# Moving the low-half subtractions of attention from VectorE to GpSimd, with narrower probability evacuation

A Trainium2 kernel in raw Bass, reviewed for correctness before it was run.

## The reference

~~~python
import numpy as np
import jax
import jax.numpy as jnp
def _softmax(x, axis=-1):
    return jax.nn.softmax(x, axis=axis)
def _gelu(x):
    return jax.nn.gelu(x, approximate=True)
def _silu(x):
    return jax.nn.silu(x)
def _sigmoid(x):
    return jax.nn.sigmoid(x)
def _layernorm(x, axis=-1, eps=1e-05):
    m = jnp.mean(x, axis=axis, keepdims=True)
    v = jnp.var(x, axis=axis, keepdims=True)
    return (x - m) / jnp.sqrt(v + eps)
def _scatter_add(tgt, idx, src, axis=0):
    return tgt.at[idx].add(src)
def _segment_sum(src, seg, n):
    return jax.ops.segment_sum(src, seg, n)
kernel_name = 'mk_macaron_d1_jaxref_r4_75b678'
def setup_inputs(seed: int=0):
    np.random.seed(seed)
    _w = jnp.asarray
    def _L0_attn_setup():
        import jax, jax.numpy as jnp
        import numpy as np
        D_MODEL = 256
        D_K = 256
        B = 4
        T = 512
        key = jax.random.key(seed)
        k_x, k_q, k_k, k_v = jax.random.split(key, 4)
        s = 1.0 / np.sqrt(D_MODEL)
        return {'x': jax.random.normal(k_x, (B, T, D_MODEL), dtype=jnp.float32), 'Wq': jax.random.normal(k_q, (D_MODEL, D_K), dtype=jnp.float32) * s, 'Wk': jax.random.normal(k_k, (D_MODEL, D_K), dtype=jnp.float32) * s, 'Wv': jax.random.normal(k_v, (D_MODEL, D_K), dtype=jnp.float32) * s}
    _L0_attn_in = _L0_attn_setup()
    def _L0_ffn_setup():
        import jax, jax.numpy as jnp
        import numpy as np
        BLOCK = 16
        _GRID = jnp.array([0.0, 0.5, 1.0, 1.5, 2.0, 3.0, 4.0, 6.0], dtype=jnp.float32)
        _MID = jnp.array([0.25, 0.75, 1.25, 1.75, 2.5, 3.5, 5.0], dtype=jnp.float32)
        def fp4_quant_dequant(x):
            shape = x.shape
            xb = x.reshape(shape[:-1] + (shape[-1] // BLOCK, BLOCK))
            scale = jnp.max(jnp.abs(xb), axis=-1, keepdims=True) / 6.0
            scale = jnp.maximum(scale, jnp.float32(1e-12))
            xn = xb / scale
            idx = jnp.searchsorted(_MID, jnp.abs(xn))
            q = _GRID[idx] * jnp.sign(xn) * scale
            return q.reshape(shape)
        def fp4_linear(x, w):
            xq = fp4_quant_dequant(x)
            wq = fp4_quant_dequant(w)
            return jnp.einsum('bsk,nk->bsn', xq, wq)
        key = jax.random.key(seed)
        k1, k2, k3, k4 = jax.random.split(key, 4)
        H, I = (256, 704)
        x = jax.random.normal(k1, (4, 1024, H), dtype=jnp.float32)
        w_gate = jax.random.normal(k2, (I, H), dtype=jnp.float32) * 0.02
        w_up = jax.random.normal(k3, (I, H), dtype=jnp.float32) * 0.02
        w_down = jax.random.normal(k4, (H, I), dtype=jnp.float32) * 0.02
        return {'x': x, 'w_gate': w_gate, 'w_up': w_up, 'w_down': w_down}
    _L0_ffn_in = _L0_ffn_setup()
    _d = {'L0_attn_x': _L0_attn_in['x'], 'L0_attn_Wq': _L0_attn_in['Wq'], 'L0_attn_Wk': _L0_attn_in['Wk'], 'L0_attn_Wv': _L0_attn_in['Wv'], 'L0_ffn_w_gate': _L0_ffn_in['w_gate'], 'L0_ffn_w_up': _L0_ffn_in['w_up'], 'L0_ffn_w_down': _L0_ffn_in['w_down']}
    _x0 = _d['L0_attn_x']
    _d['L0_attn_x'] = jax.random.normal(jax.random.fold_in(jax.random.key(seed), 1), (4, 2048, 256), dtype=_x0.dtype)
    del _x0
    return _d
def reference(L0_attn_x, L0_attn_Wq, L0_attn_Wk, L0_attn_Wv, L0_ffn_w_gate, L0_ffn_w_up, L0_ffn_w_down):
    def _L0_attn_ref(x, Wq, Wk, Wv):
        import jax, jax.numpy as jnp
        import numpy as np
        D_MODEL = 256
        D_K = 256
        B = 4
        T = 512
        Q = jnp.einsum('btd,dk->btk', x, Wq)
        K = jnp.einsum('btd,dk->btk', x, Wk)
        V = jnp.einsum('btd,dk->btk', x, Wv)
        scale = 1.0 / jnp.sqrt(jnp.asarray(D_K, dtype=x.dtype))
        scores = jnp.einsum('bqk,bsk->bqs', Q, K) * scale
        t = scores.shape[1]
        causal = jnp.triu(jnp.ones((t, t), dtype=bool), k=1)
        scores = jnp.where(causal[None, :, :], jnp.asarray(-jnp.inf, dtype=scores.dtype), scores)
        weights = jax.nn.softmax(scores, axis=-1)
        return jnp.einsum('bqs,bsk->bqk', weights, V)
    def _L0_ffn_ref(x, w_gate, w_up, w_down):
        import jax, jax.numpy as jnp
        import numpy as np
        BLOCK = 16
        _GRID = jnp.array([0.0, 0.5, 1.0, 1.5, 2.0, 3.0, 4.0, 6.0], dtype=jnp.float32)
        _MID = jnp.array([0.25, 0.75, 1.25, 1.75, 2.5, 3.5, 5.0], dtype=jnp.float32)
        def fp4_quant_dequant(x):
            shape = x.shape
            xb = x.reshape(shape[:-1] + (shape[-1] // BLOCK, BLOCK))
            scale = jnp.max(jnp.abs(xb), axis=-1, keepdims=True) / 6.0
            scale = jnp.maximum(scale, jnp.float32(1e-12))
            xn = xb / scale
            idx = jnp.searchsorted(_MID, jnp.abs(xn))
            q = _GRID[idx] * jnp.sign(xn) * scale
            return q.reshape(shape)
        def fp4_linear(x, w):
            xq = fp4_quant_dequant(x)
            wq = fp4_quant_dequant(w)
            return jnp.einsum('bsk,nk->bsn', xq, wq)
        gate = fp4_linear(x, w_gate)
        y = fp4_linear(x, w_up)
        h = jax.nn.silu(gate) * y
        return fp4_linear(h, w_down)
    x = L0_attn_x
    x = x + 0.5 * _L0_ffn_ref(_layernorm(x, axis=-1), L0_ffn_w_gate, L0_ffn_w_up, L0_ffn_w_down)
    x = x + _L0_attn_ref(_layernorm(x, axis=-1), L0_attn_Wq, L0_attn_Wk, L0_attn_Wv)
    x = x + 0.5 * _L0_ffn_ref(_layernorm(x, axis=-1), L0_ffn_w_gate, L0_ffn_w_up, L0_ffn_w_down)
    return x
_drawn_inputs = setup_inputs
def setup_inputs(seed=0):
    import zlib
    import numpy as np
    out = dict(_drawn_inputs(seed))
    spreads = {}
    factors = {}
    for name, (base, spread) in spreads.items():
        noise = np.random.default_rng([zlib.crc32(name.encode()), seed]).standard_normal(out[name].shape)
        drawn = base * np.exp(spread * noise) if base else spread * noise
        out[name] = jnp.asarray(drawn.astype(out[name].dtype))
    for name, factor in factors.items():
        out[name] = (out[name] * factor).astype(out[name].dtype)
    return out
~~~

## The kernel before

This version passed the check below.

Parts that the change does not touch are left out, as marked.

~~~python
import concourse.bass as bass
from concourse import mybir
from contextlib import ExitStack
def macaron_block_kernel(nc, x_in, wq_in, wk_in, wv_in, wg_in, wu_in, wd_in, out):
    f32, f16, bf16, i32 = mybir.dt.float32, mybir.dt.float16, mybir.dt.bfloat16, mybir.dt.int32
    ALU, ACT, AX = mybir.AluOpType, mybir.ActivationFunctionType, mybir.AxisListType
    RMAX = bass.bass_isa.ReduceOp.max
    P = 128
    B, T, D = x_in.shape
    F = wg_in.shape[0]
    NT = B * T // P
    TB = T // P
    NP = NT // 2
    BL = 16
    XB, HB = D // BL, F // BL
    KT = D // P
    FT, FR = F // P, F % P
    WR = 8
    WP = F // WR
    GT = 4
    NG = TB // GT
    GW = GT * P
    HF = F // 2
    LN_EPS = 1e-5
    SCALE_MIN = 1e-12
    SIXTH = 1.0 / 6.0
    Z_DOWN = D ** -0.5
    NUDGE = 1.0 + 3.0 * 2.0 ** -23
    MAGIC = 2.0 ** 22
    MAGIC_MIN = 1.25 * MAGIC
    SPLIT9 = 2.0 ** 15 + 1.0
    EXP_BITS = 0x7F800000
    INV_BITS = 0x7F000000
    X_UP, H_UP, W_UP = 2.0 ** 10, 2.0 ** 12, 2.0 ** 13
    assert Z_DOWN == 2.0 ** -4
    H_INV_BITS = INV_BITS + (12 << 23) - 2 ** 31
    Y_UP = 2.0 ** 6
    P_LN = 15.0 * 0.6931471805599453
    NEG = -3.0e38
    W_MIN, M_MIN = 2.0 ** -100, 2.0 ** -60
    ATTENTION = -1
    PHASES = (0, ATTENTION, NP)
    GU_ORDER = [(m, kt, pl) for m in range(2) for kt in range(KT) for pl in range(2)]
    WD_HI, WD_LO, WD_MIX, WD_HI_SHIFTED = 0, FT, 2 * FT, 2 * FT + 2
    WD_COLS = [(0, P * m) for m in range(FT)] + [(1, P * m) for m in range(FT)] + [(0, P * FT), (1, P * FT)] + [
        (0, FR + P * m) for m in range(FT)]
    DN_EV = -(-len(WD_COLS) // 4)
    DN_BANKS = (0, 1, 2, 3, 5)
    assert DN_EV == len(DN_BANKS)
    DOWN_STEPS = [(m, w + m) for m in range(FT) for w in (WD_HI, WD_LO)] + [(FT, WD_MIX), (FT, WD_MIX + 1)] + [
        (FT + 1 + m, WD_HI_SHIFTED + m) for m in range(FT)]
    ctx = ExitStack()
    with ctx:
        def sb(name, shape, dt):
            return ctx.enter_context(nc.sbuf_tensor(name, shape, dt))
        def sem(name):
            return ctx.enter_context(nc.semaphore(name))
# ... lines 58 to 74 left out
        C_G, C_U, C_D, C_V, C_M = range(5)
        ARENA = 30208
# ... lines 77 to 107 left out
        NS = TB // GT + 1
# ... lines 109 to 155 left out
        FW = F + FR
        phl = [carve(2 * WR * D, f16) for _ in range(2)] + [carve(2 * 2 * FW, f16)]
        NBW = [WR * XB, WR * XB, 2 * HB]
# ... lines 159 to 170 left out
        ps = ctx.enter_context(nc.psum_tensor("ps", [P, 8, 512], f32))
# ... lines 172 to 203 left out
        h_tr, h_T, d_mm, h_fc, d_ev, res = sem("h_transposed"), sem("h_T_ready"), sem("down_product"), sem("res_factor"), sem("down_evacuated"), sem("res_added")
        z_bn, z_stat, z_ve, z_rs, z_ru, z_z, z_hi, z_lo = (
            sem("z_" + n) for n in ("bn", "stats", "var_eps", "rstd", "rstd_up", "z", "hi", "lo"))
        aux_mm, aux_hi, aux_lo = sem("aux_product"), sem("aux_hi"), sem("aux_lo")
        s_mm, s_mask, s_cmax, s_max, s_bias = (sem(n) for n in ("scores", "scores_masked", "chunk_max", "scores_max", "exp_bias"))
        p_exp, p_hi, p_lo = sem("exp_done"), sem("prob_hi"), sem("prob_lo")
        t_full, t_read, pv_chunk = sem("blocks_transposed"), sem("blocks_read"), sem("pv_chunk")
        o_rec, o_fac, o_add = sem("rowsum_inverse"), sem("out_factor"), sem("attention_added")
        keys_copied = sem("keys_copied")
        stored = sem("stored")
        def blocks(v, tiles, n):
            return v.rearrange("p (t j b) -> p t b j", t=tiles, j=BL)
        def w_views(m):
            if m < 2:
                src = raw[m][0:WP, :].rearrange("p (r b j) -> p r b j", r=WR, j=BL)
                hl = phl[m][0:WP, :].rearrange("p (l r j b) -> p l r b j", l=2, r=WR, j=BL)
            else:
                src = raw[2].rearrange("p (t b j) -> p t b j", t=2, j=BL)
                hl = phl[2].rearrange("p (l t f) -> p l t f", l=2, t=2)[:, :, :, 0:F].rearrange(
                    "p l t (j b) -> p l t b j", j=BL)
            return src, hl[:, 0], hl[:, 1]
        def col(v, c, rows=P):
            return v[0:rows, c:c + 1]
        FIRST, END = 2, TB + 2
        def has_scores(s, last):
            return not (last and s >= TB)
        def has_next(s, last):
            return not (last and s // GT >= NG - 1)
        def has_z(s, last):
            return not (last and s // GT >= NG - 2)
        def n_chunks(i):
            return i % TB // GT + 1
        def chunks_before(i):
            return sum(n_chunks(k) for k in range(i))
        def slot_fills(s, last):
            p = [("p", c) for c in range(n_chunks(s - 2))] if s >= 2 else []
            z = [("z", k) for k in range(KT)] if s % GT == 0 and has_next(s, last) else []
            return p[:2] + z + p[2:]
        def aux_first(s):
            return s % GT != 0
        NCHUNK = chunks_before(TB)
        NFILL = sum(len(slot_fills(s, False)) for s in range(FIRST, END))
        assert NFILL % 2 == 0 and NCHUNK % 2 == 0
        def fills_before(b, s, last):
            if s < FIRST:
                return KT + sum(len(slot_fills(k, last)) for k in range(s))
            return b * NFILL + (2 * KT + sum(len(slot_fills(k, last)) for k in range(FIRST, s)))
        def fill_of(b, s, last, what):
            return fills_before(b, s, last) + slot_fills(s, last).index(what)
        def bank_of(s, last, what):
            return fill_of(0, s, last, what) % 2
        def score_base(i):
            return 0 if i % 2 == 0 else NG - n_chunks(i)
        def key_slot(c, i):
            return NS - 1 if c == 0 and i % TB < GT else c
        def next_slot(s):
            nxt = s % TB // GT + 1
            return (NS - 1, 0) if nxt == NG else (nxt, nxt % 2)
        x_dram = x_in.rearrange("b (t p) d -> b p t d", p=P)
        o_dram = out.rearrange("b (t p) d -> b p t d", p=P)
        block = ctx.enter_context(nc.Block())
        @block.sync
        def _(sp):
# ... lines 267 to 270 left out
            for n, (dst, src) in enumerate(((wq_raw, wq_in), (wk_raw, wk_in), (wv_raw, wv_in))):
                sp.dma_start(dst.rearrange("p (t k) -> p t k", t=KT),
                             src.rearrange("(t p) k -> p t k", p=P)).then_inc(ld_w[3 + n], 16)
            for b in range(B):
                sp.dma_start(x_sb[:, b * TB * D:(b + 1) * TB * D].rearrange("p (t d) -> p t d", d=D),
                             x_dram[b]).then_inc(ld_x[b], 16)
            if ATTENTION in PHASES:
                for b in range(B):
                    sp.wait_ge(aux_lo, (4 * b + 1) * GT)
                    if b:
                        sp.wait_ge(pv_chunk, b * NCHUNK)
                    for k in range(KT):
                        sp.dma_start(zT[:, k, :, 0:GW], zT[:, k, :, (NS - 1) * GW:NS * GW]).then_inc(keys_copied, 16)
                    sp.dma_start(vs[:, 0:GT, :, :], vs[:, (NS - 1) * GT:NS * GT, :, :]).then_inc(keys_copied, 16)
            for b in range(B):
                sp.wait_ge(res, NT + (b + 1) * TB + RES0)
                sp.dma_start(o_dram[b], x_sb[:, b * TB * D:(b + 1) * TB * D].rearrange("p (t d) -> p t d", d=D)
                             ).then_inc(stored, 16)
# ... lines 289 to 299 left out
        def pool_x_scale(q):
            g = nc.gpsimd
            g.wait_ge(x_rin, q + 1)
            g.tensor_tensor(blocks(xy, 2, XB), blocks(xz, 2, XB),
                            xri.rearrange("p (t b) -> p t b", t=2).unsqueeze(3).to_broadcast([P, 2, XB, BL]),
                            ALU.mult).then_inc(x_y, 1)
            g.tensor_scalar(xsp, xam, -X_UP / Z_DOWN * SIXTH, -X_UP * SCALE_MIN, ALU.mult, ALU.min).then_inc(x_sp, 1)
            g.wait_ge(x_sp, q + 1)
            g.tensor_tensor(xsa, xsp, split9[:, 0:2 * XB], ALU.mult).then_inc(x_sa, 1)
            g.wait_ge(x_sa, q + 1)
            g.tensor_tensor(xsd, xsa, xsp, ALU.subtract).then_inc(x_sd, 1)
            g.wait_ge(x_sd, q + 1)
            g.tensor_tensor(xsh, xsa, xsd, ALU.subtract).then_inc(x_sh, 1)
            g.wait_ge(x_sh, q + 1)
            g.tensor_tensor(xsl, xsp, xsh, ALU.subtract).then_inc(x_sl, 1)
        def pool_h(n, u, w):
            g = nc.gpsimd
            g.wait_ge(h_rin, n + 1)
            g.tensor_tensor(blocks(hy[u], 1, HB), blocks(h[u], 1, HB),
# ... lines 319 to 324 left out
            g.wait_ge(h_sa, n + 1)
            g.tensor_tensor(hsd[u], hsa[u], hsp[u], ALU.subtract).then_inc(h_sd, 1)
            g.wait_ge(h_sd, n + 1)
            g.tensor_tensor(hsh[u], hsa[u], hsd[u], ALU.subtract).then_inc(h_sh, 1)
            g.wait_ge(h_sh, n + 1)
            g.tensor_tensor(hsl[u], hsp[u], hsh[u], ALU.subtract).then_inc(h_sl, 1)
            if not isinstance(n, int) or n >= 4:
                g.wait_ge(d_ev, n - 3)
            g.tensor_tensor(hfc[w], hpw[u], cst[:, C_D:C_D + 1], ALU.mult).then_inc(h_fc, 1)
        def pool_res(n, u, tile):
            if isinstance(n, int):
                nc.gpsimd.wait_ge(d_ev, n + 1)
            xs = x_sb[:, bass.ds(tile * D, D)]
            nc.gpsimd.tensor_tensor(xs, xs, hr[u], ALU.add).then_inc(res, 1)
        def pool_z_rstd(g):
            nc.gpsimd.wait_ge(z_stat, g + 1)
            nc.gpsimd.tensor_tensor(zve, zmv.rearrange("p (t c) -> p t c", c=2)[:, :, 1], eps_col[:, 0:GT],
                                    ALU.add).then_inc(z_ve, 1)
            nc.gpsimd.wait_ge(z_ve, g + 1)
            nc.gpsimd.tensor_tensor(zrs, zve, half_neg[:], ALU.pow).then_inc(z_rs, 1)
            nc.gpsimd.wait_ge(z_rs, g + 1)
            nc.gpsimd.tensor_tensor(zru, zrs, x_up[:], ALU.mult).then_inc(z_ru, 1)
        def pool_pair(gp, p, odd, start=None, x23=True, x1=True):
            pool_h(2 * gp, 0, 2 * odd)
            if start is None:
                pool_res(2 * gp - 4, 0, p * 2 - 4)
            if x23:
                pool_x_scale(gp + 2)
            pool_h(2 * gp + 1, 1, 2 * odd + 1)
            if x1:
                pool_x_rstd(gp + 3)
            if start is None:
                pool_res(2 * gp - 3, 1, p * 2 - 3)
        @block.gpsimd
        def _(pool):
            g = nc.gpsimd
            for k in range(RES0):
                g.memset(res_start[:, k:k + 1], 0.0).then_inc(res, 1)
# ... lines 363 to 370 left out
            g.memset(mask[:], 0.0).then_inc(id_zeroed, 1)
            pool.wait_ge(id_zeroed, 1)
            for v in (id16[:], id32[:]):
                g.affine_select(out=v, in_=v, compare_op=ALU.not_equal, fill=1.0, base=0, pattern=[[-1, P]],
                                channel_multiplier=1)
            g.affine_select(out=mask[:], in_=mask[:], compare_op=ALU.is_ge, fill=NEG, base=0, pattern=[[-1, P]],
                            channel_multiplier=1).then_inc(consts_made, 1)
            pool.wait_ge(w_col, 4)
            g.partition_all_reduce(gam, am, P, RMAX).then_inc(w_gmax, 1)
            for m in (1, 2):
                rows = WP if m < 2 else P
                pool.wait_ge(w_rin, m + 1)
                row = raw[m][0:rows, :].rearrange("p (b j) -> p b j", j=BL)
                g.tensor_tensor(row, row, bri[m][0:rows, :].unsqueeze(2).to_broadcast([rows, NBW[m], BL]), ALU.mult
                                ).then_inc(w_y_pool, 1)
            if 0 in PHASES:
                pool_x_rstd(0)
                pool_x_scale(0)
                pool_x_rstd(1)
            pool.wait_ge(m_amax, 1)
            g.partition_all_reduce(mgm, mam, P, RMAX).then_inc(m_gmax, 1)
            for first in PHASES:
                if first == ATTENTION:
                    pool_z_rstd(1)
                    with pool.Fori(0, B * NG - 2) as i:
                        pool_z_rstd(i + 2)
                    continue
                if first == 0:
                    pool_x_scale(1)
                else:
                    for q in range(2):
                        pool_x_rstd(first + q)
                        pool_x_scale(first + q)
                pool_x_rstd(first + 2)
                pool_pair(first, 0, 0, start=0)
                pool_pair(first + 1, 1, 1, start=1)
                with pool.Fori(0, (NP - 6) // 2) as i:
                    pool_pair(i * 2 + (first + 2), i * 2 + 2, 0)
                    pool_pair(i * 2 + (first + 3), i * 2 + 3, 1)
                for k in range(NP - 4, NP):
                    pool_pair(first + k, k, k % 2, x23=(k < NP - 2), x1=(k < NP - 3))
                for k in range(4, 0, -1):
                    if k == 2 and not first:
                        pool_z_rstd(0)
                    pool_res(2 * (first + NP) - k, k % 2, NT - k)
        def act_hold_wait():
            nc.scalar.activation(act_wait_holder[:], half_neg[:, 0:1], ACT.Copy)
        def act_x_mean(q, p):
            if isinstance(q, int) and q >= 1:
                nc.scalar.wait_ge(x_nr, q)
            for t in range(2):
                i = nc.scalar.activation(xjunk[t], x_sb[:, bass.ds((p * 2 + t) * D, D)], ACT.Copy, scale=-1.0 / D,
                                         accum_out=xnm[:, t:t + 1])
            i.then_inc(x_mean, 1)
        def act_x_squares(q, p):
            nc.scalar.wait_ge(x_mean, q + 1)
            if not isinstance(q, int) or q >= 1:
# ... lines 428 to 470 left out
        def act_res(n, u, w):
# ... lines 472 to 474 left out
            nc.scalar.activation(hr[u], ps_dn, ACT.Copy, scale=hfc[w]).then_inc(d_ev, 1)
        def act_pair(gp, p, par_next, start=None, x23=True, x1=True, xt_next=True):
            for u in range(2):
                n, k = 2 * gp + u, None if start is None else 2 * start + u
# ... lines 479 to 495 left out
        def act_z_hi(g):
            nc.scalar.wait_ge(z_z, g + 1)
            nc.scalar.activation(zq[0], zf, ACT.Copy).then_inc(z_hi, 1)
        def aux_dst(u, slot, par):
            if u < KT:
                return [yT[par][:, u, pl, :] for pl in range(2)]
            t = slot * GT + 2 * (u - KT)
            return [vs[:, t:t + 2, pl, :] for pl in range(2)]
        def aux_src(u, bank=ps_a):
            return bank if u < KT else bank.rearrange("p (t d) -> p t d", d=D)
        def act_aux_hi(a, u, slot, par, bank=ps_a):
            nc.scalar.wait_ge(aux_mm, a + 1)
            nc.scalar.activation(aux_dst(u, slot, par)[0], aux_src(u, bank), ACT.Copy, scale=Y_UP / (X_UP * W_UP)
                                 ).then_inc(aux_hi, 1)
        def act_exp(q, i):
            w, c0 = (i % TB + 1) * P, score_base(i) * GW
            nc.scalar.wait_ge(s_bias, q + 1)
            if not isinstance(q, int) or q >= 1:
                nc.scalar.wait_ge(p_lo, q)
            nc.scalar.activation(prob[:, 0:w], ps_s[:, c0:c0 + w], ACT.Exp, bias=sbias[i % 2],
                                 scale=cst[:, C_M:C_M + 1], accum_out=rsum[i % 4]).then_inc(p_exp, 1)
        def act_p_hi(q, i, filled):
            w = (i % TB + 1) * P
            nc.scalar.wait_ge(p_exp, q + 1)
            nc.scalar.wait_ge(t_full, filled)
            nc.scalar.activation(pq[i % 2][0][:, 0:w], prob[:, 0:w], ACT.Copy).then_inc(p_hi, 1)
        def act_slot(b, s, last=False):
            g, q = b * NG + s // GT, b * TB + s
            if s >= 1 and has_scores(s - 1, last):
# ... lines 525 to 537 left out
        ACT_AHEAD = (("mean", 8, NP, 0), ("squares", 9, NP, 0), ("z", 9, NP, 0), ("mean", 12, NP + 1, 1),
                     ("squares", 13, NP + 1, 1), ("z", 13, NP + 1, 1), ("mean", 15, NP + 2, 2),
                     ("squares", 16, NP + 2, 2))
        X_E_SLOT = (11, 15)
# ... lines 542 to 554 left out
        def _(act):
# ... lines 556 to 562 left out
            def w_hi_part(m):
                act.wait_ge(w_q32, m + 1)
                src, hi, _ = w_views(m)
                nc.scalar.activation(hi, src, ACT.Copy).then_inc(w_hi, 1)
            def gate_up_T(mm):
                for e, (m, kt, pl) in enumerate(GU_ORDER):
# ... lines 569 to 577 left out
            for e, dst in enumerate((wqT, wkT)):
                act.wait_ge(qk_tr, e + 1)
                nc.scalar.activation(dst, ps[:, 2 + e, :], ACT.Copy).then_inc(qk_ev, 1)
            w_e_part(1)
            act.wait_ge(ld_x[0], 16)
# ... lines 583 to 633 left out
        V = nc.vector
        def dve_x_amax(q):
# ... lines 636 to 638 left out
            V.tensor_reduce(xam.rearrange("p (t b) -> p t b", t=2), blocks(xz, 2, XB), axis=AX.X, op=ALU.max,
                            apply_absolute_value=True).then_inc(x_amax, 1)
        def dve_x_nudged(q):
            V.wait_ge(x_amax, q + 1)
# ... lines 643 to 649 left out
        def dve_x_g(q):
            V.wait_ge(x_t, q + 1)
            V.scalar_tensor_tensor(xg, xe, MAGIC_MIN, xt, ALU.max, ALU.subtract).then_inc(x_g, 1)
        def dve_x_q(q, pl):
            if pl == 0:
# ... lines 655 to 671 left out
        def dve_h_amax(n, u):
            V.wait_ge(h_h, n + 1)
            V.tensor_reduce(ham[u].unsqueeze(1), blocks(h[u], 1, HB), axis=AX.X, op=ALU.max,
                            apply_absolute_value=True).then_inc(h_amax, 1)
        def dve_h_nudged(n, u):
            V.wait_ge(h_amax, n + 1)
# ... lines 678 to 698 left out
        def dve_h_g(n, u):
            V.wait_ge(h_t, n + 1)
            V.scalar_tensor_tensor(hg[u], he[u], MAGIC_MIN, ht[u], ALU.max, ALU.subtract).then_inc(h_g, 1)
        def dve_h_q(n, u, pl, first):
            if pl == 0:
# ... lines 704 to 710 left out
            if pl == 1:
                i.then_inc(h_q, 1)
        def dve_pair(gp, p, odd, start=None, x23=True):
            for u in range(2):
                n, v, k = 2 * gp + u, 1 - u, None if start is None else 2 * start + u
# ... lines 716 to 731 left out
                if u == 0 and x23:
                    dve_x_amax(gp + 2)
                if u == 1 and x23:
                    dve_x_t(gp + 2)
                dve_h_inv(n, u)
                if u == 0 and x23:
                    dve_x_nudged(gp + 2)
                if u == 0 and x23:
                    dve_x_rin(gp + 2)
                if u == 1 and x23:
                    dve_x_g(gp + 2)
                    dve_x_q(gp + 2, 0)
# ... lines 744 to 752 left out
            for t in range(GT):
                i = V.bn_aggr(zmv[:, 2 * t:2 * t + 2], zst[:, 6 * t:6 * t + 6])
            i.then_inc(z_stat, 1)
        def dve_z(g, col):
            V.wait_ge(z_ru, g + 1)
            if not isinstance(g, int) or g >= 1:
                V.wait_ge(z_hi, g)
                V.wait_ge(z_lo, g)
            for t in range(GT):
                i = V.tensor_scalar(zf[:, t * D:(t + 1) * D], x_sb[:, bass.ds(col + t * D, D)], zmv[:, 2 * t:2 * t + 1],
                                    zru[:, t:t + 1], ALU.subtract, ALU.mult)
            i.then_inc(z_z, 1)
        def dve_z_lo(g):
            V.wait_ge(z_hi, g + 1)
            V.tensor_tensor(zq[1], zf, zq[0], ALU.subtract).then_inc(z_lo, 1)
        def dve_z_T(k, fill, bank, slot):
            V.wait_ge(t_full, fill + 1)
            V.tensor_copy(zT[:, k, :, slot * GW:(slot + 1) * GW], ps_t[bank].rearrange("p (l c) -> p l c", l=2)
                          ).then_inc(t_read, 1)
        def dve_aux_lo(a, u, slot, par, bank=ps_a):
            V.wait_ge(aux_hi, a + 1)
            hi, lo = aux_dst(u, slot, par)
            V.scalar_tensor_tensor(lo, aux_src(u, bank), Y_UP / (X_UP * W_UP), hi, ALU.mult, ALU.subtract
                                   ).then_inc(aux_lo, 1)
        def dve_softmax(q, i, scored):
            n, w, c0 = n_chunks(i), (i % TB + 1) * P, score_base(i) * GW
            for c in range(n):
                V.wait_ge(s_mm, scored + (c + 1))
                end = min(w, (c + 1) * GW)
                if c == n - 1:
                    diagonal = ps_s[:, c0 + w - P:c0 + w]
                    V.tensor_tensor(diagonal, diagonal, mask[:], ALU.add).then_inc(s_mask, 1)
                    V.wait_ge(s_mask, q + 1)
                m = V.tensor_reduce(scmax[:, c:c + 1], ps_s[:, c0 + c * GW:c0 + end], axis=AX.X, op=ALU.max)
            m.then_inc(s_cmax, 1)
            V.wait_ge(s_cmax, q + 1)
            V.tensor_reduce(smax, scmax[:, 0:n], axis=AX.X, op=ALU.max, negate=True).then_inc(s_max, 1)
            V.wait_ge(s_max, q + 1)
            V.tensor_scalar(sbias[i % 2], smax, cst[:, C_M:C_M + 1], P_LN, ALU.mult, ALU.add).then_inc(s_bias, 1)
        def dve_p_lo(q, i):
            k, w = i % 2, (i % TB + 1) * P
            V.wait_ge(p_hi, q + 1)
            V.tensor_tensor(pq[k][1][:, 0:w], prob[:, 0:w], pq[k][0][:, 0:w], ALU.subtract).then_inc(p_lo, 1)
        def dve_p_T(fill, bank, chunk, idx, first):
            V.wait_ge(t_full, fill + 1)
            if not first:
                V.wait_ge(pv_chunk, chunk - 1)
            V.tensor_copy(pT[idx % 2], ps_t[bank]).then_inc(t_read, 1)
        def dve_attention_add(q, i, chunks, col):
            V.reciprocal(rrec, rsum[i % 4]).then_inc(o_rec, 1)
            V.wait_ge(o_rec, q + 1)
            V.tensor_scalar(ofac, rrec, cst[:, C_V:C_V + 1], None, ALU.mult).then_inc(o_fac, 1)
            V.wait_ge(o_fac, q + 1)
            V.wait_ge(pv_chunk, chunks)
            xs = x_sb[:, bass.ds(col, D)]
            V.scalar_tensor_tensor(xs, ps_o, ofac, xs, ALU.mult, ALU.add).then_inc(o_add, 1)
        def dve_slot(b, s, last=False):
            g, q, t = b * NG + s // GT, b * TB + s, s - 2
            fills = slot_fills(s, last)
            def evacuate(part):
                for kind, c in part:
                    fill = fill_of(b, s, last, (kind, c))
                    if kind == "z":
                        dve_z_T(c, fill, bank_of(s, last, (kind, c)), next_slot(s)[0])
                    else:
                        idx = chunks_before(t) + c
                        dve_p_T(fill, bank_of(s, last, (kind, c)), b * NCHUNK + idx, idx,
                                idx < 2)
            def aux_lo_part():
                if has_next(s, last):
                    dve_aux_lo((g + 1) * GT + s % GT, s % GT, *next_slot(s))
            early = sum(kind == "z" or c < 2 for kind, c in fills)
            evacuate(fills[:early])
            if s >= 1 and has_scores(s - 1, last):
                dve_p_lo(b * TB + (s - 1), s - 1)
            if aux_first(s):
                aux_lo_part()
            if has_scores(s, last):
                dve_softmax(q, s, b * NCHUNK + chunks_before(s))
            if not aux_first(s):
                aux_lo_part()
            evacuate(fills[early:])
            if has_z(s, last):
                if s % GT == 0:
                    dve_z_stats(g + 2, (g + 2) * (GT * D))
                if s % GT == 1:
                    dve_z(g + 2, (g + 2) * (GT * D))
                if s % GT == 2:
                    dve_z_lo(g + 2)
            for q in range(2):
                if last and s == X_RIN_SLOT[q]:
                    dve_x_amax(NP + q)
                    dve_x_nudged(NP + q)
                    dve_x_rin(NP + q)
                if last and s == X_G_SLOT[q]:
                    dve_x_t(NP + q)
                    dve_x_g(NP + q)
                    if q == 0:
                        dve_x_q(NP, 0)
                        dve_x_q(NP, 1)
            if t >= 0:
                dve_attention_add(b * TB + t, t, b * NCHUNK + chunks_before(t + 1), (b * TB + t) * D)
        X_RIN_SLOT, X_G_SLOT = (10, 14), (12, 16)
        def dve_attention(dve):
            dve.wait_ge(res, NT + RES0)
            V.memset(wait_holder[:], 0.0).then_inc(o_add, 1)
            for k in range(KT):
                dve_z_T(k, k, k, NS - 1)
            dve_z_stats(1, GT * D)
            for u in range(GT):
                dve_aux_lo(u, u, NS - 1, 0, ps_a0[u % 2])
                if u == 0:
                    dve_z(1, GT * D)
                if u == 1:
                    dve_z_lo(1)
            for s in range(FIRST):
                dve_slot(0, s)
            with dve.Fori(0, B - 1) as b:
                for s in range(FIRST, END):
                    dve_slot(b, s)
            for s in range(FIRST, END):
                dve_slot(B - 1, s, last=True)
        @block.vector
        def _(dve):
            dve.wait_ge(id_zeroed, 1)
            for m in range(3):
                rows = WP if m < 2 else P
                dve.wait_ge(ld_w[m], 16)
                V.tensor_reduce(bam[m][0:rows, :], raw[m][0:rows, :].rearrange("p (b j) -> p b j", j=BL), axis=AX.X,
                                op=ALU.max, apply_absolute_value=True).then_inc(w_amax, 1)
            dve.wait_ge(ld_w[5], 16)
            V.tensor_reduce(am[:, 3:4], wv_raw, axis=AX.X, op=ALU.max, apply_absolute_value=True).then_inc(w_col, 1)
            for m in range(3):
                rows = WP if m < 2 else P
# ... lines 887 to 925 left out
            def w_lo_part(m):
                dve.wait_ge(w_hi, m + 1)
                src, hi, lo = w_views(m)
                V.tensor_tensor(lo, src, hi, ALU.subtract).then_inc(w_lo, 1)
            w_scales(0)
            dve.wait_ge(w_rin, 1)
# ... lines 932 to 936 left out
            dve.wait_ge(v_hi, 1)
            V.scalar_tensor_tensor(wv_lo, wvr, gup[:, 3:4], wv_hi, ALU.mult, ALU.subtract).then_inc(v_hi, 1)
            w_round(0)
            dve_x_amax(0)
            dve_x_nudged(0)
            dve_x_rin(0)
            dve.wait_ge(m_done, 1)
            V.tensor_reduce(mam, ps[:, 4, :], axis=AX.X, op=ALU.max, apply_absolute_value=True).then_inc(m_amax, 1)
            w_round(1)
            w_lo_part(0)
# ... lines 947 to 978 left out
            for first in PHASES:
# ... lines 980 to 988 left out
                dve_pair(first + 1, 1, 1, start=1)
                with dve.Fori(0, (NP - 6) // 2) as i:
                    dve_pair(i * 2 + (first + 2), i * 2 + 2, 0)
                    dve_pair(i * 2 + (first + 3), i * 2 + 3, 1)
                for k in range(NP - 4, NP):
                    dve_pair(first + k, k, k % 2, x23=(k < NP - 2))
                n = 2 * (first + NP)
                dve_h_t(n - 1, 1)
                dve_h_g(n - 1, 1)
                dve_h_q(n - 1, 1, 0, False)
                dve_h_q(n - 1, 1, 1, False)
                if not first:
                    dve.wait_ge(res, GT + RES0)
                    dve_z_stats(0, 0)
                    dve_z(0, 0)
                    dve_z_lo(0)
        def pe_x_T(q):
            nc.tensor.wait_ge(x_q, q + 1)
            if not isinstance(q, int) or q >= 1:
                nc.tensor.wait_ge(x_T, q)
            for c in range(2 * 2 * KT):
                i = nc.tensor.transpose(ps_xT[:, c * P:(c + 1) * P], xq[:, c * P:(c + 1) * P], id16[:])
            i.then_inc(x_tr, 1)
        def pe_h_T(n, u):
            nc.tensor.wait_ge(h_q, n + 1)
            if not isinstance(n, int) or n >= 1:
                nc.tensor.wait_ge(h_T, n)
            for c in range(2 * F // P):
                i = nc.tensor.transpose(ps_hT[:, c * P:(c + 1) * P], hq[u][:, c * P:(c + 1) * P], id16[:])
            i.then_inc(h_tr, 1)
        def pe_down(n, u):
# ... lines 1020 to 1025 left out
            i.then_inc(d_mm, 1)
        def pe_pair(gp, par, start=None, xt_next=True):
            for u in range(2):
                n, k = 2 * gp + u, None if start is None else 2 * start + u
# ... lines 1030 to 1043 left out
        def gate_up(par, u, which):
# ... lines 1045 to 1052 left out
            return i
        def pe_z_T(g, k, fill, bank):
            if k == 0:
                nc.tensor.wait_ge(z_lo, g + 1)
            if not isinstance(fill, int) or fill >= 2:
                nc.tensor.wait_ge(t_read, fill - 1)
            for pl in range(2):
                for t in range(GT):
# ... lines 1061 to 1064 left out
        PASSES = ((0, 0), (0, 1), (1, 0))
        def pe_aux(a, u, slot, bank=ps_a):
            if not isinstance(a, int) or a > GT:
                nc.tensor.wait_ge(aux_lo, a)
            elif a >= 2:
                nc.tensor.wait_ge(aux_lo, a - 1)
            if u < KT:
                for s, (k, (ml, zl)) in enumerate((k, p) for k in range(KT) for p in PASSES):
                    i = nc.tensor.matmul(bank, m_sb[:, k, ml, u * P:(u + 1) * P],
                                         zT[:, k, zl, slot * GW:(slot + 1) * GW], start=(s == 0),
                                         stop=(s == KT * 3 - 1))
            else:
                for t in range(2):
                    c = slot * GW + (2 * (u - KT) + t) * P
                    for s, (k, (zl, wl)) in enumerate((k, p) for k in range(KT) for p in PASSES):
                        i = nc.tensor.matmul(bank[:, t * D:(t + 1) * D], zT[:, k, zl, c:c + P], wv_sb[:, k, wl, :],
                                             start=(s == 0), stop=(s == KT * 3 - 1))
            i.then_inc(aux_mm, 1)
        def pe_scores(i):
            i %= TB
            y = yT[i // GT % 2]
            qc = i % GT * P
            for c in range(n_chunks(i)):
                w = min((i + 1) * P - c * GW, GW)
                k0, c0 = key_slot(c, i) * GW, (score_base(i) + c) * GW
                for s, (k, (yl, zl)) in enumerate((k, p) for k in range(KT) for p in PASSES):
                    m = nc.tensor.matmul(ps_s[:, c0:c0 + w], y[:, k, yl, qc:qc + P], zT[:, k, zl, k0:k0 + w],
                                         start=(s == 0), stop=(s == KT * 3 - 1))
                m.then_inc(s_mm, 1)
        def pe_prob_T(i, c, fill, bank):
            nc.tensor.wait_ge(t_read, fill - 1)
            n = min(GT, i + 1 - c * GT)
            for pl in range(2):
                for k in range(n):
                    t = nc.tensor.transpose(ps_t[bank][:, pl * GW + k * P:pl * GW + (k + 1) * P],
                                            pq[i % 2][pl][:, (c * GT + k) * P:(c * GT + k + 1) * P], id16[:])
            t.then_inc(t_full, 1)
        def pe_pv(i, c, fill, par):
            nc.tensor.wait_ge(t_read, fill + 1)
            n = min(GT, i + 1 - c * GT)
            for k in range(n):
                vt = key_slot(c, i) * GT + k
                for s, (pl, vl) in enumerate(PASSES):
                    m = nc.tensor.matmul(ps_o, pT[par][:, pl * GW + k * P:pl * GW + (k + 1) * P], vs[:, vt, vl, :],
                                         start=(c == 0 and k == 0 and s == 0),
                                         stop=(c == i // GT and k == n - 1 and s == 2))
            m.then_inc(pv_chunk, 1)
        def pe_slot(b, s, last=False):
            g, q, t, i = b * NG + s // GT, b * TB + s, s - 2, s % TB
            nt = n_chunks(t) if t >= 0 else 0
            def transpose(c):
                pe_prob_T(t, c, fill_of(b, s, last, ("p", c)), bank_of(s, last, ("p", c)))
            if t >= 0:
                nc.tensor.wait_ge(p_lo, b * TB + (t + 1))
            def aux():
                if has_next(s, last):
                    if s % GT == 0:
                        nc.tensor.wait_ge(t_read, fill_of(b, s, last, ("z", KT - 1)) + 1)
                    pe_aux((g + 1) * GT + s % GT, s % GT, next_slot(s)[0])
            for c in range(min(2, nt)):
                transpose(c)
            if s % GT == 0 and has_next(s, last):
                for k in range(KT):
                    pe_z_T(g + 1, k, fill_of(b, s, last, ("z", k)), bank_of(s, last, ("z", k))).then_inc(t_full, 1)
            if aux_first(s):
                aux()
            if has_scores(s, last):
                if 2 <= i < TB // 2:
                    nc.tensor.wait_ge(p_exp, q - 1)
                elif s:
# ... lines 1135 to 1142 left out
            for c in range(nt):
                if c + 2 < nt:
                    transpose(c + 2)
                if c == 0:
                    if t % GT == 0:
                        nc.tensor.wait_ge(aux_lo, (b * NG + t // GT + 1) * GT)
                    nc.tensor.wait_ge(o_add, b * TB + (t + 1))
                pe_pv(t, c, fill_of(b, s, last, ("p", c)), (chunks_before(t) + c) % 2)
        def pe_attention(pe):
            for k in range(KT):
                pe_z_T(0, k, k, k).then_inc(t_full, 1)
            pe.wait_ge(t_read, KT)
            for u in range(GT):
                pe_aux(u, u, NS - 1, ps_a0[u % 2])
# ... lines 1157 to 1225 left out
_INS = ["L0_attn_x", "L0_attn_Wq", "L0_attn_Wk", "L0_attn_Wv", "L0_ffn_w_gate", "L0_ffn_w_up", "L0_ffn_w_down"]
def kernel(**inputs):
# ... lines 1228 to 1233 left out
    for name in _INS:
        a = _np.ascontiguousarray(inputs[name])
        arrays[f"in_{name}_dram"] = a
        args.append(nc.dram_tensor(f"in_{name}_dram", a.shape, _mybir.dt.from_np(a.dtype), kind="ExternalInput").ap())
    out = nc.dram_tensor("out_0_dram", inputs["L0_attn_x"].shape, _mybir.dt.float32, kind="ExternalOutput").ap()
# ... lines 1239 to 1242 left out
~~~

## The change

The change takes load off VectorE during attention. The fp32-minus-high-half subtractions that produce `zq[1]` and `pq[k][1]` move to GpSimd as `pool_z_lo` and `pool_p_lo`. A new `pool_slot` walks the same slots as the other engines and also absorbs the group `pool_z_rstd` calls that used to have their own loop. The copy of transposed probabilities out of PSUM now covers only the 128-column blocks that the transposes wrote, counted by `blocks_in`.

~~~diff
--- before.py
+++ after.py
@@ -232,8 +232,10 @@
         def has_z(s, last):
             return not (last and s // GT >= NG - 2)
         def n_chunks(i):
             return i % TB // GT + 1
+        def blocks_in(i, c):
+            return min(GT, i + 1 - c * GT)
         def chunks_before(i):
             return sum(n_chunks(k) for k in range(i))
         def slot_fills(s, last):
             p = [("p", c) for c in range(n_chunks(s - 2))] if s >= 2 else []
@@ -343,8 +345,23 @@
             nc.gpsimd.wait_ge(z_ve, g + 1)
             nc.gpsimd.tensor_tensor(zrs, zve, half_neg[:], ALU.pow).then_inc(z_rs, 1)
             nc.gpsimd.wait_ge(z_rs, g + 1)
             nc.gpsimd.tensor_tensor(zru, zrs, x_up[:], ALU.mult).then_inc(z_ru, 1)
+        def pool_z_lo(g):
+            nc.gpsimd.wait_ge(z_hi, g + 1)
+            nc.gpsimd.tensor_tensor(zq[1], zf, zq[0], ALU.subtract).then_inc(z_lo, 1)
+        def pool_p_lo(q, i):
+            k, w = i % 2, (i % TB + 1) * P
+            nc.gpsimd.wait_ge(p_hi, q + 1)
+            nc.gpsimd.tensor_tensor(pq[k][1][:, 0:w], prob[:, 0:w], pq[k][0][:, 0:w], ALU.subtract).then_inc(p_lo, 1)
+        def pool_slot(b, s, last=False):
+            if s >= 1 and has_scores(s - 1, last):
+                pool_p_lo(b * TB + (s - 1), s - 1)
+            if has_z(s, last):
+                if s % GT == 0:
+                    pool_z_rstd(b * NG + (s // GT + 2))
+                if s % GT == 2:
+                    pool_z_lo(b * NG + (s // GT + 2))
         def pool_pair(gp, p, odd, start=None, x23=True, x1=True):
             pool_h(2 * gp, 0, 2 * odd)
             if start is None:
                 pool_res(2 * gp - 4, 0, p * 2 - 4)
@@ -391,10 +408,16 @@
             g.partition_all_reduce(mgm, mam, P, RMAX).then_inc(m_gmax, 1)
             for first in PHASES:
                 if first == ATTENTION:
                     pool_z_rstd(1)
-                    with pool.Fori(0, B * NG - 2) as i:
-                        pool_z_rstd(i + 2)
+                    pool_z_lo(1)
+                    for s in range(FIRST):
+                        pool_slot(0, s)
+                    with pool.Fori(0, B - 1) as b:
+                        for s in range(FIRST, END):
+                            pool_slot(b, s)
+                    for s in range(FIRST, END):
+                        pool_slot(B - 1, s, last=True)
                     continue
                 if first == 0:
                     pool_x_scale(1)
                 else:
@@ -411,8 +434,10 @@
                     pool_pair(first + k, k, k % 2, x23=(k < NP - 2), x1=(k < NP - 3))
                 for k in range(4, 0, -1):
                     if k == 2 and not first:
                         pool_z_rstd(0)
+                    if k == 1 and not first:
+                        pool_z_lo(0)
                     pool_res(2 * (first + NP) - k, k % 2, NT - k)
         def act_hold_wait():
             nc.scalar.activation(act_wait_holder[:], half_neg[:, 0:1], ACT.Copy)
         def act_x_mean(q, p):
@@ -761,11 +786,8 @@
             for t in range(GT):
                 i = V.tensor_scalar(zf[:, t * D:(t + 1) * D], x_sb[:, bass.ds(col + t * D, D)], zmv[:, 2 * t:2 * t + 1],
                                     zru[:, t:t + 1], ALU.subtract, ALU.mult)
             i.then_inc(z_z, 1)
-        def dve_z_lo(g):
-            V.wait_ge(z_hi, g + 1)
-            V.tensor_tensor(zq[1], zf, zq[0], ALU.subtract).then_inc(z_lo, 1)
         def dve_z_T(k, fill, bank, slot):
             V.wait_ge(t_full, fill + 1)
             V.tensor_copy(zT[:, k, :, slot * GW:(slot + 1) * GW], ps_t[bank].rearrange("p (l c) -> p l c", l=2)
                           ).then_inc(t_read, 1)
@@ -788,17 +810,14 @@
             V.wait_ge(s_cmax, q + 1)
             V.tensor_reduce(smax, scmax[:, 0:n], axis=AX.X, op=ALU.max, negate=True).then_inc(s_max, 1)
             V.wait_ge(s_max, q + 1)
             V.tensor_scalar(sbias[i % 2], smax, cst[:, C_M:C_M + 1], P_LN, ALU.mult, ALU.add).then_inc(s_bias, 1)
-        def dve_p_lo(q, i):
-            k, w = i % 2, (i % TB + 1) * P
-            V.wait_ge(p_hi, q + 1)
-            V.tensor_tensor(pq[k][1][:, 0:w], prob[:, 0:w], pq[k][0][:, 0:w], ALU.subtract).then_inc(p_lo, 1)
-        def dve_p_T(fill, bank, chunk, idx, first):
+        def dve_p_T(fill, bank, n, chunk, idx, first):
             V.wait_ge(t_full, fill + 1)
             if not first:
                 V.wait_ge(pv_chunk, chunk - 1)
-            V.tensor_copy(pT[idx % 2], ps_t[bank]).then_inc(t_read, 1)
+            dst, src = (v.rearrange("p (l c) -> p l c", l=2)[:, :, 0:n * P] for v in (pT[idx % 2], ps_t[bank]))
+            V.tensor_copy(dst, src).then_inc(t_read, 1)
         def dve_attention_add(q, i, chunks, col):
             V.reciprocal(rrec, rsum[i % 4]).then_inc(o_rec, 1)
             V.wait_ge(o_rec, q + 1)
             V.tensor_scalar(ofac, rrec, cst[:, C_V:C_V + 1], None, ALU.mult).then_inc(o_fac, 1)
@@ -815,17 +834,15 @@
                     if kind == "z":
                         dve_z_T(c, fill, bank_of(s, last, (kind, c)), next_slot(s)[0])
                     else:
                         idx = chunks_before(t) + c
-                        dve_p_T(fill, bank_of(s, last, (kind, c)), b * NCHUNK + idx, idx,
+                        dve_p_T(fill, bank_of(s, last, (kind, c)), blocks_in(t, c), b * NCHUNK + idx, idx,
                                 idx < 2)
             def aux_lo_part():
                 if has_next(s, last):
                     dve_aux_lo((g + 1) * GT + s % GT, s % GT, *next_slot(s))
             early = sum(kind == "z" or c < 2 for kind, c in fills)
             evacuate(fills[:early])
-            if s >= 1 and has_scores(s - 1, last):
-                dve_p_lo(b * TB + (s - 1), s - 1)
             if aux_first(s):
                 aux_lo_part()
             if has_scores(s, last):
                 dve_softmax(q, s, b * NCHUNK + chunks_before(s))
@@ -836,10 +853,8 @@
                 if s % GT == 0:
                     dve_z_stats(g + 2, (g + 2) * (GT * D))
                 if s % GT == 1:
                     dve_z(g + 2, (g + 2) * (GT * D))
-                if s % GT == 2:
-                    dve_z_lo(g + 2)
             for q in range(2):
                 if last and s == X_RIN_SLOT[q]:
                     dve_x_amax(NP + q)
                     dve_x_nudged(NP + q)
@@ -862,10 +877,8 @@
             for u in range(GT):
                 dve_aux_lo(u, u, NS - 1, 0, ps_a0[u % 2])
                 if u == 0:
                     dve_z(1, GT * D)
-                if u == 1:
-                    dve_z_lo(1)
             for s in range(FIRST):
                 dve_slot(0, s)
             with dve.Fori(0, B - 1) as b:
                 for s in range(FIRST, END):
@@ -1000,9 +1013,8 @@
                 if not first:
                     dve.wait_ge(res, GT + RES0)
                     dve_z_stats(0, 0)
                     dve_z(0, 0)
-                    dve_z_lo(0)
         def pe_x_T(q):
             nc.tensor.wait_ge(x_q, q + 1)
             if not isinstance(q, int) or q >= 1:
                 nc.tensor.wait_ge(x_T, q)
@@ -1092,17 +1104,17 @@
                                          start=(s == 0), stop=(s == KT * 3 - 1))
                 m.then_inc(s_mm, 1)
         def pe_prob_T(i, c, fill, bank):
             nc.tensor.wait_ge(t_read, fill - 1)
-            n = min(GT, i + 1 - c * GT)
+            n = blocks_in(i, c)
             for pl in range(2):
                 for k in range(n):
                     t = nc.tensor.transpose(ps_t[bank][:, pl * GW + k * P:pl * GW + (k + 1) * P],
                                             pq[i % 2][pl][:, (c * GT + k) * P:(c * GT + k + 1) * P], id16[:])
             t.then_inc(t_full, 1)
         def pe_pv(i, c, fill, par):
             nc.tensor.wait_ge(t_read, fill + 1)
-            n = min(GT, i + 1 - c * GT)
+            n = blocks_in(i, c)
             for k in range(n):
                 vt = key_slot(c, i) * GT + k
                 for s, (pl, vl) in enumerate(PASSES):
                     m = nc.tensor.matmul(ps_o, pT[par][:, pl * GW + k * P:pl * GW + (k + 1) * P], vs[:, vt, vl, :],
~~~

## The check

The check is the build for the chip, then a run in the instruction-level simulator with its race detector on. The run must end, and the outputs must be finite and agree with the reference within bounds. The ways it can end:

A. it passes
B. a data race: two accesses to the same memory (SBUF, PSUM or DRAM) that nothing orders, a PSUM bank conflict among them
C. a semaphore race: a wait that different increments can meet, or an increment or clear that is not ordered with a wait and can change what the wait sees
D. deadlock or hang: instructions wait on each other for ever, whether the build finds the cycle, the simulator stops, or the run times out
E. NaN or inf turns up in an output or on the way
F. wrong values: finite, but they differ from the reference by more than the check allows
G. a read of memory that was never written or still holds another tile's data, or an access out of bounds
H. the build refuses the kernel: no space, an operand or instruction that the hardware rules do not allow, or a check of the builder such as low-precision accumulation
I. the chip stops the program with an error

## The review, before the run

Sizes: B=4, TB=16, GT=4, NG=4, NP=32, so PHASES = (0, -1, 32), FIRST=2 and END=18.

**Moved writes, checked**
- `pq[k][1]`: GpSimd writes it after `wait_ge(p_hi, q + 1)`. ACT raises `p_hi` only after `wait_ge(t_full, filled)`, so the transposes of tile q-2 have finished. PE reads after `wait_ge(p_lo, b * TB + (t + 1))`.
- `prob`: `act_exp` waits `p_lo >= q`, which now counts GpSimd's read. Safe.
- `zf`, `zq`: `dve_z` waits `z_hi >= g` and `z_lo >= g` before it rewrites `zf`. `z_lo(g)` follows `z_hi(g)`, `z_z(g)` and VectorE's earlier `t_full` waits for group g-1, so `zq[1]` is free. PE waits `z_lo >= g+1`.

**Ordering VectorE loses by no longer waiting on `p_hi`**
- `V.reciprocal(rrec, rsum[i % 4])` has no wait of its own. The `t_full` wait in `dve_p_T` of the same slot still implies exp(t), through PE, `p_lo` and `p_hi`.
- `sbias[i % 2]` was last read by exp(s-2), which the same chain covers.
- `ps_s`: PE waits on `p_exp` before writing scores. For 2 <= i < 8, even and odd tiles use disjoint banks, so softmax(s) does not meet exp(s-1).

**Counts**
- `z_rstd`: groups 0 and 1 are explicit. `pool_slot` gives 2 at s=0, then 3 to 6 in trip 0 (s=4, 8, 12, 16), and so on up to 15.
- `z_lo`: one per group, GpSimd only.
- `p_lo`: s-1 from 0 upward, 64 in total, GpSimd only.
- `z_lo(0)` before the last `pool_res` needs only ACT and VectorE work that does not depend on that add.

**Narrow copy**
- PE writes `n` blocks per plane, the copy moves `n * P` columns per plane, and `pe_pv` reads `n` blocks. All three use `blocks_in`. Shapes agree and numerics are unchanged.

**Least trust: GpSimd's program order in the last batch**
The second FFN starts early, inside the last batch's attention slots. `ACT_AHEAD` puts mean of pair NP in slot 8, squares and z in slot 9, and mean of NP+1 in slot 12. VectorE runs `dve_x_rin(NP)` in slot 10 and `dve_x_t(NP)`, `dve_x_g(NP)` in slot 12.

Those steps need GpSimd's `pool_x_rstd(NP)` and `pool_x_scale(NP)`. The bodies of `pool_x_rstd` and the ACT z step are not shown. However, `act_x_mean` waits `x_nr >= q`, the names and sequence make `x_nr` the product of `pool_x_rstd`, and `x_y` is visibly raised by `pool_x_scale`.

Before the change, GpSimd's attention work ended with `pool_z_rstd(15)`, whose statistics come from slot 4 of the last batch. It then went on to `pool_x_rstd(first + q)` and `pool_x_scale(first + q)` while slots 9 to 16 ran on the other engines.

Now `for s in range(FIRST, END): pool_slot(B - 1, s, last=True)` stands in front of them, and every slot up to 16 waits for a probability tile. No FFN call was placed inside `pool_slot`.

- Phase 0 leaves `x_nr` at 32. ACT's z for pair 32 in slot 9 needs 33, and mean of pair 33 in slot 12 visibly waits for 33.
- `x_nr` = 33 needs `pool_x_rstd(32)`, which GpSimd issues only after `pool_slot(3, 17)`.
- `pool_slot(3, 10)` waits `p_hi >= 3*16 + 9 + 1 = 58`. Tile 9's high half belongs to ACT slot 10, so ACT, held in slot 9, has raised at most 57.

ACT waits for GpSimd and GpSimd waits for ACT. The engine queues run in order (the Trainium skill, "PSUM — Partial Sum Buffer", calls them strict FIFO), so neither can skip ahead. PE then starves too, and VectorE on `t_full`. Even if the slot 9 step did not wait, the visible slot 12 wait closes the same cycle, and so does the need for `x_y`.

Nothing in the first three batches uses the lookahead, so the run should get there without an earlier race.

Chances: A 4%, B 5%, C 2%, D 85%, E 0.5%, F 1%, G 0.5%, H 1.5%, I 0.5%.
Forecast: D.

## The result

The version deadlocked.

~~~text
DeadlockException: Deadlock detected!
simulate(): machine quiescent with 26 timeline(s) still parked — deadlock:
  core 0 I-2112: parked on SemWait { wait: SyncWait { sync_type: semaphore, id: 148, ant_name: Some("x_mean_rstd"), wait_mode: sem_ge_imm, wait_value: Some(33), wait_reg: None }, receive_overhead_ns: 4 }
  core 0 I-4552: parked on SemWait { wait: SyncWait { sync_type: semaphore, id: 201, ant_name: Some("aux_hi"), wait_mode: sem_ge_imm, wait_value: Some(63), wait_reg: None }, receive_overhead_ns: 7 }
  core 0 I-4554: parked on DeviceAcquire { device: Engine { engine: DVE, component: WAIT_STAGE }, role: OTHER, parts: DeviceParts { mask: 65535, mode: 0 } }
  core 0 I-4556: parked on DeviceAcquire { device: Engine { engine: DVE, component: WAIT_STAGE }, role: OTHER, parts: DeviceParts { mask: 65535, mode: 0 } }
  core 0 I-4558: parked on DeviceAcquire { device: Engine { engine: DVE, component: WAIT_STAGE }, role: OTHER, parts: DeviceParts { mask: 65535, mode: 0 } }
  core 0 I-4560: parked on DeviceAcquire { device: Engine { engine: DVE, component: WAIT_STAGE }, role: OTHER, parts: DeviceParts { mask: 65535, mode: 0 } }
  core 0 I-4562: parked on DeviceAcquire { device: Engine { engine: DVE, component: WAIT_STAGE }, role: OTHER, parts: DeviceParts { mask: 65535, mode: 0 } }
  core 0 I-4564: parked on DeviceAcquire { device: Engine { engine: DVE, component: WAIT_STAGE }, role: OTHER, parts: DeviceParts { mask: 65535, mode: 0 } }
  core 0 I-4566: parked on DeviceAcquire { device: Engine { engine: DVE, component: WAIT_STAGE }, role: OTHER, parts: DeviceParts { mask: 65535, mode: 0 } }
  core 0 I-763: parked on SemWait { wait: SyncWait { sync_type: semaphore, id: 209, ant_name: Some("prob_hi"), wait_mode: sem_ge_imm, wait_value: Some(58), wait_reg: None }, receive_overhead_ns: 35 }
  core 0 I-765: parked on DeviceAcquire { device: Engine { engine: Pool, component: WAIT_STAGE }, role: OTHER, parts: DeviceParts { mask: 65535, mode: 0 } }
  core 0 I-767: parked on DeviceAcquire { device: Engine { engine: Pool, component: WAIT_STAGE }, role: OTHER, parts: DeviceParts { mask: 65535, mode: 0 } }
  core 0 I-769: parked on DeviceAcquire { device: Engine { engine: Pool, component: WAIT_STAGE }, role: OTHER, parts: DeviceParts { mask: 65535, mode: 0 } }
  core 0 I-771: parked on DeviceAcquire { device: Engine { engine: Pool, component: WAIT_STAGE }, role: OTHER, parts: DeviceParts { mask: 65535, mode: 0 } }
  core 0 I-773: parked on DeviceAcquire { device: Engine { engine: Pool, component: WAIT_STAGE }, role: OTHER, parts: DeviceParts { mask: 65535, mode: 0 } }
[cut]
~~~

## The repair

A later version passed the same check. Against the failing version:

~~~diff
--- before.py
+++ after.py
@@ -355,18 +355,24 @@
             nc.gpsimd.tensor_tensor(pq[k][1][:, 0:w], prob[:, 0:w], pq[k][0][:, 0:w], ALU.subtract).then_inc(p_lo, 1)
         def pool_slot(b, s, last=False):
             if s >= 1 and has_scores(s - 1, last):
                 pool_p_lo(b * TB + (s - 1), s - 1)
             if has_z(s, last):
                 if s % GT == 0:
                     pool_z_rstd(b * NG + (s // GT + 2))
                 if s % GT == 2:
                     pool_z_lo(b * NG + (s // GT + 2))
+            for q in range(3):
+                if last and s == X_RSTD_SLOT[q]:
+                    pool_x_rstd(NP + q)
+                if last and q < 2 and s == X_Y_SLOT[q]:
+                    pool_x_scale(NP + q)
+        X_RSTD_SLOT, X_Y_SLOT = (9, 13, 16), (11, 15)
         def pool_pair(gp, p, odd, start=None, x23=True, x1=True):
             pool_h(2 * gp, 0, 2 * odd)
             if start is None:
                 pool_res(2 * gp - 4, 0, p * 2 - 4)
             if x23:
                 pool_x_scale(gp + 2)
             pool_h(2 * gp + 1, 1, 2 * odd + 1)
             if x1:
                 pool_x_rstd(gp + 3)
@@ -414,23 +420,19 @@
                         pool_slot(0, s)
                     with pool.Fori(0, B - 1) as b:
                         for s in range(FIRST, END):
                             pool_slot(b, s)
                     for s in range(FIRST, END):
                         pool_slot(B - 1, s, last=True)
                     continue
                 if first == 0:
                     pool_x_scale(1)
-                else:
-                    for q in range(2):
-                        pool_x_rstd(first + q)
-                        pool_x_scale(first + q)
-                pool_x_rstd(first + 2)
+                    pool_x_rstd(2)
                 pool_pair(first, 0, 0, start=0)
                 pool_pair(first + 1, 1, 1, start=1)
                 with pool.Fori(0, (NP - 6) // 2) as i:
                     pool_pair(i * 2 + (first + 2), i * 2 + 2, 0)
                     pool_pair(i * 2 + (first + 3), i * 2 + 3, 1)
                 for k in range(NP - 4, NP):
                     pool_pair(first + k, k, k % 2, x23=(k < NP - 2), x1=(k < NP - 3))
                 for k in range(4, 0, -1):
                     if k == 2 and not first:
~~~

## Which parts matter

Each of these was run through the same check:

- only the part of the repair at lines 364 to 364 (from `def pool_pair(gp, p, odd, start=None, x23=True, x1=True):`) of the failing version: failed with a data race ("RaceCondition: Single-core race (core 0) / READ(arena) without proper synchronization with prior op WRITE(arena) which is Pool instruction #977, but this READ is only synchronized with Pool instructions through #975. / Prior Instruction I-820 :  PL TensorTensor wait:S[x_squares]>=33 out=[dt.float32@arena_set+16:[[30208, 128], [1, 2]]] in=[dt.float32@arena_set+8:[[30208, 128], [1, 2]], dt.float32@eps_col_set+4:[[6, 128], [1, 2]]] op=AluOpType.add  update:S[x_var_eps]++1")
- only the part of the repair at lines 423 to 427 (from `else:`) of the failing version: deadlocked, as before

## Why

**Where the order went wrong.** GpSimd gained a walk over all attention slots, ending with `pool_slot(B - 1, s, last=True)` for s = 2 to 17, then `continue`. The second FFN's first scale work, `pool_x_rstd(first + q)` and `pool_x_scale(first + q)` with `first` = NP = 32, still sits in the next pass of `for first in PHASES`. In GpSimd's stream it now comes after `pool_slot(3, 17)`.

ACT and VectorE begin that FFN inside the last batch. `ACT_AHEAD` lists `("squares", 9, NP, 0), ("z", 9, NP, 0)`, and VectorE runs `dve_x_rin(NP + q)` in slots 10 and 14. In the version before, GpSimd's loop ended with `pool_z_rstd(15)`. Its statistics come from `dve_z_stats` in slot 4 of the last batch, so GpSimd then stood ready for this lookahead.

**The parked waits, counted.**
- GpSimd is parked on `prob_hi` >= 58. In `pool_p_lo`, q + 1 = 58 gives q = 57 = 3*16 + 9, which is issued by `pool_slot(3, 10)`.
- VectorE is parked on `aux_hi` >= 63. In `dve_aux_lo`, a = 62 = (g + 1)*4 + s % 4, so g = 14 and s = 10 of the last batch. It had already passed the wait for 62 in slot 9.
- I-2112 is parked on `x_mean_rstd` >= 33. Phase 0 calls `pool_x_rstd` for 0 to 31, which is 32 increments if each call raises the semaphore once.

ACT had therefore finished the aux step of slot 9 but neither the aux step nor the high half of slot 10. Of the listed ACT uses of pair NP's result, the z step of slot 9 fits. `act_x_mean(33)` in slot 12 would need the same 33, but it lies later.

**The cycle in code order.** On ACT, the wait for 33 in slot 9 precedes the `act_p_hi` of tile 9, so `p_hi` stops at 57. On GpSimd, the wait for 58 in slot 10 precedes `pool_x_rstd(32)`, the call that would bring 33. Neither queue can skip ahead. VectorE is a bystander, waiting for ACT's aux copy of slot 10.

**The repair.** Two edits are needed together.
- Lines added to `pool_slot` with `X_RSTD_SLOT, X_Y_SLOT = (9, 13, 16), (11, 15)` issue the scale work where its producers and consumers are. `pool_x_rstd(32)` now comes right after slot 9's `pool_p_lo`, ahead of the wait for 58. `pool_x_scale(32)` in slot 11 follows `dve_x_rin` of slot 10 and serves `dve_x_t` in slot 12. The second pair follows the same pattern in slots 13, 15 and 16.
- Removing the `else:` branch, and narrowing `pool_x_rstd(first + 2)` to `pool_x_rstd(2)` in phase 0, takes away the second issue of the same calls.

The runs of parts agree. Without the added lines the machine deadlocks as before, because GpSimd still issues nothing that raises 33 ahead of its wait for 58. With only the added lines the run ends in a data race and reports no deadlock; GpSimd's program then holds `pool_x_rstd(32)` to `pool_x_rstd(34)` and `pool_x_scale(32)` and `pool_x_scale(33)` twice. The race message names a GpSimd write that waits on `x_squares` >= 33, a wait already met when the second copy issues.

The repair cures the cycle by reordering. It leaves `pool_z_lo`, `pool_p_lo`, `blocks_in` and the narrower copy as they were, so those lines need no change in themselves, although the wait on `p_hi` in `pool_p_lo` is GpSimd's side of the cycle.

**Not settled.** The message does not print I-2112's engine. ACT follows from the counts and from `act_x_mean` waiting on `x_nr`, and the z step's body is left out. That `x_nr` is the semaphore printed as `x_mean_rstd` is read from the names, since the line that makes it is left out. The race text does not say which copy I-820 is, nor name the reader.

## On a chip

It would hang on a chip as well: GpSimd and ACT each stand at a semaphore wait that only a later instruction of the other can satisfy. This rests on the order in the code and on the Trainium skill, "PSUM — Partial Sum Buffer", which calls these engine queues strict FIFO; no chip run is shown.

## The review in hindsight

The review forecast D and named the cycle that the parked waits show. The deciding step was reading GpSimd's program past the end of the attention loop and setting it against `ACT_AHEAD`: "`x_nr` = 33 needs `pool_x_rstd(32)`, which GpSimd issues only after `pool_slot(3, 17)`." The two values it worked out, 33 and 58, are the values in the message.

It also handled the missing z body soundly, by noting that the printed slot 12 wait in `act_x_mean` closes the same cycle. The counts from the tool place the stop at slot 9.

One side remark was wrong. "VectorE on `t_full`" does not match the tool, which has VectorE parked on `aux_hi` >= 63. In slot 10 the first two evacuations concern tile 8, whose low half GpSimd had already written in slot 9, so VectorE gets past them. As `aux_first(10)` holds, it then stops at `dve_aux_lo`. This does not touch the cycle.

## What to carry to other kernels

When an engine receives new work inside a loop, list what that engine issues after the loop and check whether any other engine waits for it during the loop. An engine that used to run ahead may have been serving a lookahead merely by finishing early. When such work is moved into the loop, remove the old issue too: here the added calls alone gave a race and the removal alone gave the same deadlock.
